# A change to a kernel

A Trainium2 kernel in Tile for eight cores. Each change is traced through the code before it is run; then its result is given, and at the end why.

## The inputs

From the reference program:

~~~python
kernel_name = 'mk_conv_attn_hybrid_d2_conv_nhwc256_5f5611'
~~~

The reference program's inputs, by name, type and shape, before any split over the cores:

~~~text
x: bfloat16 [8, 32, 32, 256]
L0_conv_Wq: bfloat16 [256, 256]
L0_conv_Wk: bfloat16 [256, 256]
L0_conv_Wv: bfloat16 [256, 256]
L0_conv_Wo: bfloat16 [256, 256]
L0_conv_ln_g: bfloat16 [32]
L0_conv_ln_b: bfloat16 [32]
L1_attn_Wk: bfloat16 [256, 256]
L1_attn_Wq: bfloat16 [256, 256]
L1_attn_Wv: bfloat16 [256, 256]
L1_ffn_Wr: bfloat16 [256, 8]
L1_ffn_br: bfloat16 [8]
L1_ffn_W1: bfloat16 [8, 256, 256]
L1_ffn_b1: bfloat16 [8, 256]
L1_ffn_g1: bfloat16 [8, 256]
L1_ffn_be1: bfloat16 [8, 256]
L1_ffn_m1: bfloat16 [8, 256]
L1_ffn_v1: bfloat16 [8, 256]
L1_ffn_W2: bfloat16 [8, 256, 256]
L1_ffn_b2: bfloat16 [8, 256]
L1_ffn_g2: bfloat16 [8, 256]
L1_ffn_be2: bfloat16 [8, 256]
L1_ffn_m2: bfloat16 [8, 256]
L1_ffn_v2: bfloat16 [8, 256]
L1_ffn_Wo: bfloat16 [8, 256, 256]
L1_ffn_bo: bfloat16 [8, 256]
~~~

## The kernel

This version passes the check below.

~~~python
import math
import numpy as np
import ml_dtypes
import concourse.bass as bass
from concourse import mybir
import concourse.libnrt as libnrt
BF = mybir.dt.bfloat16
F32 = mybir.dt.float32
U16 = mybir.dt.uint16
U32 = mybir.dt.uint32
ALU = mybir.AluOpType
ACT = mybir.ActivationFunctionType
AX = mybir.AxisListType
EN = mybir.EngineType
POOL = EN.Pool
GROUPS = [list(range(8))]
NH = 8
MW = 60 * 32
LAG = 2
ZW = 1
KINDS = "CBBCCABB"
LNEXP = "natural_log_exp_and_others"
def input_shard_spec():
    return {"x": (("core_a", "core_b", "hbm"), None, None, None)}
def _bf(a):
    return np.ascontiguousarray(a).astype(ml_dtypes.bfloat16)
def _tables():
    h = np.arange(NH, dtype=np.float64)
    gam = 1.0 - 2.0 ** (-2.0 - 5.0 * h / NH)
    jr = np.arange(4)[:, None, None, None]
    j2 = np.arange(32)[None, :, None, None]
    d1 = (np.arange(60) - 28)[None, None, :, None]
    i2 = np.arange(32)[None, None, None, :]
    dist = (np.abs(d1 - jr) + np.abs(i2 - j2)).reshape(128, MW)
    mask = gam[:, None, None] ** dist[None]
    half = 1.0 / 10000.0 ** np.linspace(0.0, 1.0, 16)
    ang = np.repeat(half, 2)
    i = np.arange(32)
    n = (i[:, None] + i[None, :]).reshape(1024)
    sin = np.sin(n[None, :] * ang[:, None])
    cos = np.cos(n[None, :] * ang[:, None])
    a1 = (gam[:, None, None] ** np.abs(i[:, None] - i[None, :])[None]).sum(-1)
    rs = (a1[:, :, None] * a1[:, None, :]).reshape(NH, 1024)
    qs = 32.0 ** -0.5 / np.sqrt(rs)
    qt = np.zeros((128, 2, 2, 1024))
    for hh in range(NH):
        p = slice(32 * (hh % 4), 32 * (hh % 4) + 32)
        qt[p, hh // 4, 0] = cos * qs[hh][None]
        qt[p, hh // 4, 1] = sin * qs[hh][None]
    kt = np.stack([np.tile(cos, (4, 1)), np.tile(sin, (4, 1))], 1)
    ident = np.eye(128)
    rot = np.zeros((128, 128))
    for m in range(64):
        rot[2 * m + 1, 2 * m] = -1.0
        rot[2 * m, 2 * m + 1] = 1.0
    blk = np.kron(np.eye(4), np.ones((32, 32)))
    cen = np.eye(128) - blk / 32.0
    caus = np.where(np.arange(128)[None, :] > np.arange(128)[:, None], -1.0e30, 0.0)
    cp = np.concatenate([ident, rot, cen, blk / 32.0, caus, np.ones((128, 128))], 1)
    g8 = np.kron(np.eye(16), np.ones((8, 8))) / 8.0
    return _bf(mask), _bf(qt), _bf(kt), _bf(cp), g8.astype(np.float32)
def _drive(*gens):
    live = [[g, n] for g, n in gens]
    while live:
        for ent in list(live):
            for _ in range(ent[1]):
                try:
                    next(ent[0])
                except StopIteration:
                    live.remove(ent)
                    break
def kernel(tc, ins, outs):
    nc = tc.nc
    out = outs[0].rearrange("b h w c -> b (h w) c")
    mask_d, qt_d, kt_d, cp_d, g8_d = _tables()
    mask_d = nc.inline_tensor(mask_d, name="c_mask")
    qt_d = nc.inline_tensor(qt_d, name="c_qt")
    kt_d = nc.inline_tensor(kt_d, name="c_kt")
    cp_d = nc.inline_tensor(cp_d, name="c_pack")
    g8_d = nc.inline_tensor(g8_d, name="c_g8")
    a2_dram = nc.dram_tensor("a2_scratch", (8, 256), BF)
    w_dram = [nc.dram_tensor("w_scratch%d" % i, (8, 512), BF) for i in range(2)]
    from contextlib import ExitStack
    with ExitStack() as st:
        cst = st.enter_context(tc.sbuf_pool(name="cst", bufs=1))
        wk = st.enter_context(tc.sbuf_pool(name="wk", bufs=2))
        sm = st.enter_context(tc.sbuf_pool(name="sm", bufs=2))
        msk_cm = ExitStack()
        msk = msk_cm.enter_context(tc.sbuf_pool(name="msk", bufs=1, side="right"))
        pro_cm = ExitStack()
        pro = pro_cm.enter_context(tc.sbuf_pool(name="pro", bufs=1))
        sml = st.enter_context(tc.psum_pool(name="sml", bufs=2))
        ndp = st.enter_context(tc.psum_pool(name="ndp", bufs=2))
        big_cm = ExitStack()
        big = big_cm.enter_context(tc.psum_pool(name="big", bufs=2))
        st.enter_context(tc.manual_schedule(engines={EN.PE, EN.Activation, EN.DVE}))
        def bigt(shape, dt=F32):
            return big.tile(shape, dt, name="bigt", tag="big")
        def ndt(shape, dt=F32):
            return ndp.tile(shape, dt, name="ndt", tag="ndt")
        def smlt(shape, dt=F32):
            return sml.tile(shape, dt, name="smlt", tag="sml")
        xd = ins["x"].rearrange("b h w c -> (b h w) c").rearrange("(t p) c -> p t c", p=128)
        x_sb = cst.tile([128, 8, 256], BF, name="x_sb")
        cp = cst.tile([128, 6, 128], BF, name="cp")
        cpd = cp_d[:].rearrange("p (a b) -> p a b", a=6)
        nc.scalar.dma_start(out=cp[:, 0:2], in_=cpd[:, 0:2])
        for q in range(2):
            nc.sync.dma_start(out=x_sb[:, 4 * q:4 * q + 4], in_=xd[:, 4 * q:4 * q + 4])
        ident, rot, cen, blk, caus = (cp[:, i] for i in range(5))
        ones = cp[:, 5]
        def wload(name, eng):
            t = (cst if name == "L1_attn_Wv" else pro).tile([128, 2, 256], BF, name="ld_" + name)
            eng.dma_start(out=t[:], in_=ins[name].rearrange("(o p) i -> p o i", p=128))
            return t
        wk0 = wload("L0_conv_Wk", nc.scalar)
        wq0 = wload("L0_conv_Wq", nc.scalar)
        g8 = pro.tile([128, 128], F32, name="g8")
        nc.gpsimd.dma_start(out=g8[:], in_=g8_d[:])
        ktab = pro.tile([128, 2, 1024], BF, name="ktab")
        qtab = pro.tile([128, 2, 2, 1024], BF, name="qtab")
        mask = msk.tile([128, NH, MW], BF, name="mask")
        def tabs(t, d, c):
            nc.sync.dma_start(out=t[:, :, 512 * c:512 * c + 512], in_=d[:, :, 512 * c:512 * c + 512])
        def maskload(h):
            nc.sync.dma_start(out=mask[:, h:h + 2], in_=mask_d[h:h + 2].rearrange("h p c -> p h c"))
        tabs(ktab, kt_d, 0)
        tabs(qtab[:, 0], qt_d[:, 0], 0)
        wv0 = wload("L0_conv_Wv", nc.scalar)
        nc.scalar.dma_start(out=cp[:, 2:6], in_=cpd[:, 2:6])
        maskload(0)
        maskload(2)
        tabs(ktab, kt_d, 1)
        tabs(qtab[:, 1], qt_d[:, 1], 0)
        maskload(4)
        maskload(6)
        tabs(qtab[:, 0], qt_d[:, 0], 1)
        tabs(qtab[:, 1], qt_d[:, 1], 1)
        wo0 = wload("L0_conv_Wo", nc.sync)
        wq1 = wload("L1_attn_Wq", nc.sync)
        wk1 = wload("L1_attn_Wk", nc.sync)
        wv1 = wload("L1_attn_Wv", nc.sync)
        wr1 = cst.tile([128, 2, 8], BF, name="wr1")
        nc.sync.dma_start(out=wr1[:], in_=ins["L1_ffn_Wr"].rearrange("(o p) e -> p o e", p=128))
        lng = pro.tile([2, 32], BF, name="lng")
        nc.gpsimd.dma_start(out=lng[0:1], in_=ins["L0_conv_ln_g"].rearrange("(o p) -> o p", o=1))
        nc.gpsimd.dma_start(out=lng[1:2], in_=ins["L0_conv_ln_b"].rearrange("(o p) -> o p", o=1))
        br = pro.tile([128, 8], BF, name="br")
        nc.gpsimd.dma_start(out=br[:], in_=ins["L1_ffn_br"].rearrange("(o e) -> o e", o=1).broadcast_to([128, 8]))
        names = ["b1", "g1", "be1", "m1", "v1", "b2", "g2", "be2", "m2", "v2", "bo"]
        vec = pro.tile([8, 11, 256], BF, name="vec")
        for i, n in enumerate(names):
            nc.gpsimd.dma_start(out=vec[:, i], in_=ins["L1_ffn_" + n][:, :])
        W1 = cst.tile([128, 8, 2, 256], BF, name="W1")
        W2 = cst.tile([128, 8, 2, 256], BF, name="W2")
        W3 = cst.tile([128, 8, 2, 256], BF, name="W3")
        for t, n in ((W2, "W2"), (W3, "Wo"), (W1, "W1")):
            for q in range(2):
                nc.sync.dma_start(out=t[:, 4 * q:4 * q + 4], in_=ins["L1_ffn_" + n][4 * q:4 * q + 4].rearrange("e (o p) h -> p e o h", p=128))
        eps = cst.tile([128, 2], F32, name="eps")
        nc.vector.memset(eps[:, 0:1], 1e-5)
        nc.vector.memset(eps[:, 1:2], 1e-3)
        nc.scalar.preload_act_table_set(LNEXP)
        def rsqrt(o, i, e, s=1.0):
            p = o.shape[0]
            t = sm.tile([p] + list(o.shape[1:]), F32, name="rs_t")
            nc.scalar.activation(t[:], i, ACT.Ln, bias=eps[:p, e:e + 1], scale=s)
            nc.scalar.activation(o, t[:], ACT.Exp, scale=-0.5)
        zer = cst.tile([128, 128], BF, name="zer")
        nc.vector.memset(zer[:].bitcast(U32), 0)
        xT = []
        bst = sm.tile([128, 2, 2, 6], F32, name="bst")
        mv = sm.tile([128, 2, 2], F32, name="mv")
        for q in range(2):
            xt = ndt([128, 2, 512], BF)
            xT.append(xt)
            for kt in range(2):
                for t in range(4):
                    nc.tensor.transpose(xt[:, kt, 128 * t:128 * t + 128], x_sb[:, 4 * q + t, 128 * kt:128 * kt + 128], ident)
            for kt in range(2):
                nc.vector.bn_stats(bst[:, kt, q], xt[:, kt])
        wq_sb = pro.tile([128, 2, 2, 2, 128], BF, name="wq_sb")
        wk_sb = pro.tile([128, 2, 2, 2, 128], BF, name="wk_sb")
        IR = cp[:, 0:2].rearrange("p a b -> p (a b)")
        for src, dst in ((wk0, wk_sb), (wq0, wq_sb)):
            ps = bigt([128, 2, 2, 256])
            for kt in range(2):
                for o in range(2):
                    nc.tensor.matmul(ps[:, kt, o], src[:, o, 128 * kt:128 * kt + 128], IR, start=True, stop=True)
            nc.scalar.copy(dst[:].rearrange("p a b c d -> p (a b c d)"), ps[:].rearrange("p a b c -> p (a b c)"))
        wps = smlt([128, 512])
        def warm(n):
            for _ in range(n):
                nc.tensor.matmul(wps[:], zer[:], x_sb[:, 0:2].rearrange("p a b -> p (a b)"), start=True, stop=True)
        for kt in range(2):
            nc.vector.bn_aggr(mv[:, kt], bst[:, kt])
            nc.vector.scalar_tensor_tensor(mv[:, kt, 1:2], mv[:, kt, 0:1], mv[:, kt, 0:1], mv[:, kt, 1:2], ALU.mult, ALU.add)
        warm(4)
        gps = smlt([128, 2, 2])
        nc.tensor.matmul(gps[:].rearrange("p a b -> p (a b)"), g8[:], mv[:].rearrange("p a b -> p (a b)"), start=True, stop=True)
        warm(4)
        gv = sm.tile([128, 2], F32, name="gv")
        gst = sm.tile([128, 2, 2], F32, name="gst")
        nc.vector.tensor_copy(gst[:], gps[:])
        for kt in range(2):
            nc.vector.scalar_tensor_tensor(gv[:, kt:kt + 1], gst[:, kt, 0:1], gst[:, kt, 0:1], gst[:, kt, 1:2], ALU.mult, ALU.subtract)
        gr = sm.tile([128, 2], F32, name="gr")
        rsqrt(gr[:], gv[:], 0, -1.0)
        gnm = sm.tile([128, 2], F32, name="gnm")
        nc.vector.scalar_tensor_tensor(gnm[:], gst[:, :, 0], -1.0, gr[:], ALU.mult, ALU.mult)
        xn = [[pro.tile([128, 512], BF, name="xn%d%d" % (kt, c)) for c in range(2)] for kt in range(2)]
        for c in range(2):
            nc.scalar.activation(xn[0][c][:], xT[c][:, 0], ACT.Identity, bias=gnm[:, 0:1], scale=gr[:, 0:1])
            nc.vector.tensor_scalar(xn[1][c][:], xT[c][:, 1], gr[:, 1:2], gnm[:, 1:2], ALU.mult, ALU.add)
        qp = cst.tile([128, 2, 1024], BF, name="qp")
        kp = cst.tile([128, 2, 1024], BF, name="kp")
        def qk_proj(dst, w, tab, hg, c):
            cs = slice(512 * c, 512 * c + 512)
            pb, pa = smlt([128, 512]), smlt([128, 512])
            for v, ps in ((1, pb), (0, pa)):
                for kt in range(2):
                    nc.tensor.matmul(ps[:], w[:, kt, hg, v], xn[kt][c][:], start=kt == 0, stop=kt == 1)
            rb = pro.tile([128, 512], BF, name="rb", bufs=2)
            nc.scalar.copy(rb[:], pb[:])
            ta = pro.tile([128, 512], BF, name="ta", bufs=2)
            nc.vector.tensor_tensor(ta[:], pa[:], tab[:, 0, cs], ALU.mult)
            nc.vector.tensor_tensor(rb[:], rb[:], tab[:, 1, cs], ALU.mult)
            nc.vector.tensor_tensor(dst[:, hg, cs], ta[:], rb[:], ALU.add)
        v_sb = cst.tile([128, 8, 256], BF, name="v_sb")
        def v_proj(j):
            ps = smlt([128, 2, 256])
            for u in range(2):
                for kt in range(2):
                    nc.tensor.matmul(ps[:, u], xn[kt][j // 2][:, 128 * (2 * (j % 2) + u):128 * (2 * (j % 2) + u) + 128], wv_sb[:, kt], start=kt == 0, stop=kt == 1)
            nc.scalar.copy(v_sb[:, 2 * j:2 * j + 2].rearrange("p a b -> p (a b)"), ps[:].rearrange("p a b -> p (a b)"))
        qk_proj(kp, wk_sb, ktab, 0, 0)
        qk_proj(qp, wq_sb, qtab[:, 0], 0, 0)
        wv_sb = pro.tile([128, 2, 256], BF, name="wv_sb")
        ps = smlt([128, 2, 2, 128])
        for kt in range(2):
            for o in range(2):
                nc.tensor.matmul(ps[:, kt, o], wv0[:, o, 128 * kt:128 * kt + 128], cen, start=True, stop=True)
        nc.scalar.copy(wv_sb[:].rearrange("p a b -> p (a b)"), ps[:].rearrange("p a b c -> p (a b c)"))
        for j in range(2):
            v_proj(j)
        def proj():
            v_proj(2)
            qk_proj(kp, wk_sb, ktab, 0, 1)
            yield
            v_proj(3)
            yield
            qk_proj(kp, wk_sb, ktab, 1, 0)
            yield
            qk_proj(qp, wq_sb, qtab[:, 1], 1, 0)
            yield
            qk_proj(kp, wk_sb, ktab, 1, 1)
            yield
            for hg in range(2):
                qk_proj(qp, wq_sb, qtab[:, hg], hg, 1)
                yield
        lgb = cst.tile([128, 2], F32, name="lgb")
        woT = cst.tile([128, 2, 256], BF, name="woT")
        wqkT = pro.tile([128, 2, 2, 256], BF, name="wqkT")
        wqk = cst.tile([128, 2, 256], BF, name="wqk")
        brf = cst.tile([128, 8], F32, name="brf")
        a1 = cst.tile([128, 16], F32, name="a1")
        c1 = cst.tile([128, 16], F32, name="c1")
        nc2 = cst.tile([128, 16], F32, name="nc2")
        cw = cst.tile([8, 256], BF, name="cw")
        a2b = pro.tile([128, 8, 256], BF, name="a2b")
        def prep():
            lrep = pro.tile([2, 4, 32], BF, name="lrep")
            nc.vector.tensor_copy(lrep[:], lng[:].unsqueeze(1).broadcast_to([2, 4, 32]))
            ps = smlt([128, 2])
            nc.tensor.matmul(ps[:], lrep[:].rearrange("p a b -> p (a b)"), cp[:2, 0, 0:2], start=True, stop=True)
            nc.vector.tensor_copy(lgb[:], ps[:])
            nc.vector.tensor_copy(brf[:], br[:])
            ps = smlt([128, 2, 2, 128])
            for o in range(2):
                for i in range(2):
                    nc.tensor.matmul(ps[:, i, o], wo0[:, o, 128 * i:128 * i + 128], ident, start=True, stop=True)
            nc.vector.tensor_copy(woT[:].rearrange("p a b -> p (a b)"), ps[:].rearrange("p a b c -> p (a b c)"))
            yield
            for n, src in enumerate((wq1, wk1)):
                ps = smlt([128, 2, 2, 128])
                for o in range(2):
                    for i in range(2):
                        nc.tensor.matmul(ps[:, i, o], src[:, o, 128 * i:128 * i + 128], ident, start=True, stop=True)
                nc.vector.tensor_copy(wqkT[:, n].rearrange("p a b -> p (a b)"), ps[:].rearrange("p a b c -> p (a b c)"))
                yield
            ps = smlt([128, 2, 256])
            for ct in range(2):
                for ht in range(2):
                    nc.tensor.matmul(ps[:, ct], wqkT[:, 0, ht, 128 * ct:128 * ct + 128], wqkT[:, 1, ht], start=ht == 0, stop=ht == 1)
            nc.vector.tensor_scalar(wqk[:].rearrange("p a b -> p (a b)"), ps[:].rearrange("p a b -> p (a b)"), 1.0 / 16.0, None, ALU.mult)
            yield
            V = {n: vec[:, i] for i, n in enumerate(names)}
            aff = pro.tile([8, 4, 256], F32, name="aff")
            tv = pro.tile([8, 2, 256], F32, name="tv")
            for l in range(2):
                s = str(l + 1)
                rsqrt(tv[:, 0], V["v" + s], 1)
                nc.vector.tensor_tensor(aff[:, 2 * l], tv[:, 0], V["g" + s], ALU.mult)
                nc.vector.tensor_tensor(tv[:, 1], V["b" + s], V["m" + s], ALU.subtract)
                nc.vector.tensor_tensor(tv[:, 1], tv[:, 1], aff[:, 2 * l], ALU.mult)
                nc.vector.tensor_tensor(aff[:, 2 * l + 1], tv[:, 1], V["be" + s], ALU.add)
                yield
            a2bf = pro.tile([8, 256], BF, name="a2bf")
            nc.vector.tensor_copy(a2bf[:], aff[:, 2])
            nc.sync.dma_start(out=a2_dram[:, :], in_=a2bf[:])
            nc.sync.dma_start(out=a2b[:].rearrange("p a b -> p (a b)"), in_=a2_dram[:, :].rearrange("e k -> (e k)").rearrange("(o n) -> o n", o=1).broadcast_to([128, 2048]))
            idf = pro.tile([8, 8], F32, name="idf")
            nc.vector.tensor_copy(idf[:], cp[:8, 0, :8])
            ps = smlt([128, 4, 2, 8])
            for v in range(4):
                for k in range(2):
                    nc.tensor.transpose(ps[:, v, k], aff[:, v, 128 * k:128 * k + 128], idf[:])
            nc.vector.tensor_copy(a1[:], ps[:, 0].rearrange("p a b -> p (a b)"))
            nc.vector.tensor_copy(c1[:], ps[:, 1].rearrange("p a b -> p (a b)"))
            nc.vector.tensor_scalar(nc2[:], ps[:, 3].rearrange("p a b -> p (a b)"), -1.0, None, ALU.mult)
            c2bf = pro.tile([128, 16], BF, name="c2bf")
            nc.vector.tensor_copy(c2bf[:], ps[:, 3].rearrange("p a b -> p (a b)"))
            yield
            c2d = pro.tile([128, 16, 8], BF, name="c2d")
            nc.vector.memset(c2d[:], 0.0)
            for e in range(8):
                for k in range(2):
                    nc.vector.tensor_copy(c2d[:, 2 * e + k, e:e + 1], c2bf[:, 8 * k + e:8 * k + e + 1])
            yield
            ps = smlt([8, 256])
            for e in range(8):
                for k in range(2):
                    nc.tensor.matmul(ps[:], c2d[:, 2 * e + k], W3[:, e, k], start=(e == 0 and k == 0), stop=(e == 7 and k == 1))
            nc.vector.tensor_tensor(cw[:], ps[:], V["bo"], ALU.add)
            yield
            for k in range(2):
                nc.gpsimd.tensor_tensor(W2[:, :, k], W2[:, :, k], a2b[:], ALU.mult)
                yield
        GT = [None, None]
        def retention():
            units = [(ih, hg, jt) for ih in range(2) for hg in range(2) for jt in range(8)]
            pas, nd, late_abs, nrm = {}, {}, [], {}
            todo = []
            def tail(ih, hg):
                num, den = nd.pop((ih, hg))
                nb = wk.tile([128, 512], BF, name="nb")
                nc.scalar.copy(nb[:], num[:])
                dc = wk.tile([128, 512], BF, name="dc", bufs=1)
                nc.vector.tensor_scalar(dc[:], den[:], 1.0, 50000.0, ALU.max, ALU.min)
                yield
                sq = wk.tile([128, 2, 512], BF, name="sq", bufs=1)
                nc.vector.tensor_tensor(sq[:, 0], nb[:], nb[:], ALU.mult)
                nc.scalar.activation(sq[:, 1], dc[:], ACT.Square, scale=math.sqrt(1e-5))
                yield
                vps = smlt([128, 512])
                nc.tensor.matmul(vps[:], blk, sq[:, 0], start=True, stop=False)
                nc.tensor.matmul(vps[:], blk, sq[:, 1], start=False, stop=True)
                lt = wk.tile([128, 512], BF, name="lt", bufs=1)
                lf = wk.tile([128, 512], F32, name="lf", bufs=1)
                nc.scalar.activation(lf[:], vps[:], ACT.Ln)
                nc.scalar.activation(lt[:], lf[:], ACT.Exp, scale=-0.5)
                yield
                nc.vector.tensor_tensor(nb[:], nb[:], lt[:], ALU.mult)
                nrm[hg] = nb
                yield
                if hg:
                    gt = wk.tile([128, 2, 512], BF, name="gt")
                    for g in range(2):
                        nc.scalar.activation(gt[:, g], nrm[g][:], ACT.Gelu, bias=lgb[:, 1:2], scale=lgb[:, 0:1])
                    nc.scalar.preload_act_table_set(LNEXP)
                    GT[ih] = gt
            for idx in range(len(units) + LAG):
                old = idx - LAG
                if old >= 0:
                    oih, ohg, ojt = units[old]
                    if ojt == 0:
                        nd[oih, ohg] = ndt([128, 512]), ndt([128, 512])
                    num, den = nd[oih, ohg]
                    opas = pas.pop(old)
                S = []
                if idx < len(units):
                    ih, hg, jt = units[idx]
                for u in range(2):
                    if idx < len(units):
                        S.append(bigt([128, 2, 512]))
                        for _ in range(ZW if u else 0):
                            nc.tensor.matmul(S[u][:, 0], zer[:], qp[:, hg, 512 * ih:512 * ih + 512], start=True, stop=True)
                        for h in (2 * u, 2 * u + 1):
                            nc.tensor.matmul(S[u][:, h % 2], kp[32 * h:32 * h + 32, hg, 128 * jt:128 * jt + 128], qp[32 * h:32 * h + 32, hg, 512 * ih:512 * ih + 512], start=True, stop=True, tile_position=(32 * h, 0))
                    if old >= 0:
                        for h in range(4):
                            sl = slice(512 * (h % 2), 512 * (h % 2) + 512)
                            if u == 0:
                                hh = 4 * ohg + h
                                nc.tensor.matmul(num[32 * h:32 * h + 32], v_sb[:, ojt, 32 * hh:32 * hh + 32], opas[h // 2][0][:, sl], start=ojt == 0, stop=ojt == 7, tile_position=(0, 32 * h))
                            else:
                                nc.tensor.matmul(den[32 * h:32 * h + 32], ones[:, 0:32], opas[h // 2][1][:, sl], start=ojt == 0, stop=ojt == 7, tile_position=(0, 32 * h))
                if idx < len(units):
                    o = (16 * ih - 4 * jt + 28) * 32
                    mine, absn = [], []
                    for u in range(2):
                        P = wk.tile([128, 1024], BF, name="P", bufs=6)
                        A = wk.tile([128, 1024], BF, name="A", bufs=6)
                        mine.append((P, A))
                        M = mask[:, 4 * hg + 2 * u:4 * hg + 2 * u + 2, o:o + 512]
                        P3 = P[:].rearrange("p (a b) -> p a b", a=2)
                        kind = KINDS[(2 * idx + u) % len(KINDS)]
                        if kind == "A":
                            nc.vector.tensor_tensor(P3, S[u][:], M, ALU.mult)
                        else:
                            Sb = wk.tile([128, 2, 512], BF, name="Sb", bufs=3)
                            nc.scalar.copy(Sb[:], S[u][:])
                            (nc.gpsimd if kind == "C" else nc.vector).tensor_tensor(P3, Sb[:], M, ALU.mult)
                        (absn if kind == "C" else late_abs).append((P, A))
                    for P, A in late_abs:
                        nc.vector.tensor_scalar(A[:].bitcast(U16), P[:].bitcast(U16), 0x7FFF, None, ALU.bitwise_and)
                    late_abs = absn
                    pas[idx] = mine
                else:
                    for P, A in late_abs:
                        nc.vector.tensor_scalar(A[:].bitcast(U16), P[:].bitcast(U16), 0x7FFF, None, ALU.bitwise_and)
                    late_abs = []
                if old >= 0 and ojt == 7:
                    todo.append(tail(oih, ohg))
                if todo:
                    try:
                        next(todo[0])
                    except StopIteration:
                        todo.pop(0)
                yield
            while todo:
                try:
                    next(todo[0])
                    yield
                except StopIteration:
                    todo.pop(0)
        yT = cst.tile([128, 2, 1024], BF, name="yT")
        v1 = cst.tile([128, 8, 256], BF, name="v1")
        def layernorm(src, yb, nt):
            bs = sm.tile([128, nt, 6], F32, name="ln_bs")
            m = sm.tile([128, nt, 2], F32, name="ln_mv")
            for t in range(nt):
                nc.vector.bn_stats(bs[:, t], src[:, t])
            for t in range(nt):
                nc.vector.bn_aggr(m[:, t], bs[:, t])
            yield
            r = sm.tile([128, nt], F32, name="ln_r")
            rsqrt(r[:], m[:, :, 1], 0)
            yield
            for t in range(nt):
                nc.vector.tensor_scalar(yb[:, t], src[:, t], m[:, t, 0:1], r[:, t:t + 1], ALU.subtract, ALU.mult)
        T2 = [None, None]
        Y2 = [None, None]
        WB = [None, None]
        WT = [None, None]
        def chain(ih):
            gt = GT[ih]
            t1 = ch.tile([128, 4, 256], F32, name="t1", bufs=1)
            for q in range(2):
                ps = smlt([128, 2, 256])
                for u in range(2):
                    t = 2 * q + u
                    for k in range(2):
                        nc.tensor.matmul(ps[:, u], gt[:, k, 128 * t:128 * t + 128], woT[:, k], start=k == 0, stop=k == 1)
                nc.vector.tensor_tensor(t1[:, 2 * q:2 * q + 2], ps[:], x_sb[:, 4 * ih + 2 * q:4 * ih + 2 * q + 2], ALU.add)
                yield
            y = ch.tile([128, 4, 256], BF, name="y", bufs=1)
            yield from layernorm(t1, y, 4)
            yield
            ps = smlt([128, 2, 512], BF)
            for t in range(4):
                for k in range(2):
                    nc.tensor.transpose(ps[:, k, 128 * t:128 * t + 128], y[:, t, 128 * k:128 * k + 128], ident)
            nc.scalar.copy(yT[:, :, 512 * ih:512 * ih + 512], ps[:])
            yield
            G = ch.tile([128, 2, 512], BF, name="G", bufs=1)
            for m in range(2):
                ps = smlt([128, 512])
                for k in range(2):
                    nc.tensor.matmul(ps[:], wqk[:, k, 128 * m:128 * m + 128], yT[:, k, 512 * ih:512 * ih + 512], start=k == 0, stop=k == 1)
                nc.scalar.copy(G[:, m], ps[:])
            yield
            for q in range(2):
                ps = smlt([128, 2, 256])
                for u in range(2):
                    t = 4 * ih + 2 * q + u
                    for k in range(2):
                        nc.tensor.matmul(ps[:, u], yT[:, k, 128 * t:128 * t + 128], wv1[:, k], start=k == 0, stop=k == 1)
                nc.scalar.copy(v1[:, 4 * ih + 2 * q:4 * ih + 2 * q + 2], ps[:])
                yield
            t2 = ch.tile([128, 4, 256], F32, name="t2", bufs=2)
            T2[ih] = t2
            for t in range(4):
                tt = 4 * ih + t
                n = 128 * (tt + 1)
                cs = [(c, min(512, n - c)) for c in range(0, n, 512)]
                pss = []
                mx = sm.tile([128, 2], F32, name="mx")
                for ci, (c, w) in enumerate(cs):
                    ps = (ndt if ih else smlt)([128, 512])
                    pss.append(ps)
                    last = c + w == n
                    for k in range(2):
                        nc.tensor.matmul(ps[:, :w], G[:, k, 128 * t:128 * t + 128], yT[:, k, c:c + w], start=k == 0, stop=(k == 1 and not last))
                    if last:
                        nc.tensor.matmul(ps[:, w - 128:w], ident, caus, start=False, stop=True)
                    nc.vector.tensor_reduce(mx[:, ci:ci + 1], ps[:, :w], AX.X, ALU.max, negate=True)
                if len(cs) > 1:
                    nc.vector.tensor_tensor(mx[:, 0:1], mx[:, 0:1], mx[:, 1:2], ALU.min)
                yield
                pe = ch.tile([128, 1024], BF, name="pe", bufs=2)
                rsum = sm.tile([128, 2], F32, name="rsum")
                for ci, (c, w) in enumerate(cs):
                    nc.scalar.activation(pe[:, c:c + w], pss[ci][:, :w], ACT.Exp, bias=mx[:, 0:1], accum_out=rsum[:, ci:ci + 1])
                if len(cs) > 1:
                    nc.vector.tensor_tensor(rsum[:, 0:1], rsum[:, 0:1], rsum[:, 1:2], ALU.add)
                yield
                pt = smlt([128, 8, 128], BF)
                for s in range(tt + 1):
                    nc.tensor.transpose(pt[:, s], pe[:, 128 * s:128 * s + 128], ident)
                pT = ch.tile([128, 8, 128], BF, name="pT", bufs=2)
                (nc.scalar.copy if ih else nc.vector.tensor_copy)(pT[:, :tt + 1], pt[:, :tt + 1])
                yield
                ri = sm.tile([128, 1], F32, name="ri")
                nc.vector.reciprocal(ri[:], rsum[:, 0:1])
                po = smlt([128, 256])
                for s in range(tt + 1):
                    nc.tensor.matmul(po[:], pT[:, s], v1[:, s], start=s == 0, stop=s == tt)
                nc.vector.scalar_tensor_tensor(t2[:, t], po[:], ri[:], t1[:, t], ALU.mult, ALU.add)
                yield
            y2 = ch.tile([128, 4, 256], BF, name="y", bufs=1)
            yield from layernorm(t2, y2, 4)
            yield
            ps = smlt([128, 2, 512], BF)
            for t in range(4):
                for k in range(2):
                    nc.tensor.transpose(ps[:, k, 128 * t:128 * t + 128], y2[:, t, 128 * k:128 * k + 128], ident)
            y2T = ch.tile([128, 2, 512], BF, name="y2T", bufs=2)
            Y2[ih] = y2T
            nc.scalar.copy(y2T[:], ps[:])
            yield
            ps = smlt([128, 4, 8])
            for t in range(4):
                for k in range(2):
                    nc.tensor.matmul(ps[:, t], y2T[:, k, 128 * t:128 * t + 128], wr1[:, k], start=k == 0, stop=k == 1)
            lg = sm.tile([128, 32], F32, name="lg")
            nc.vector.tensor_scalar(lg[:], ps[:].rearrange("p a b -> p (a b)"), 0.125, None, ALU.mult)
            la = cst.tile([128, 8, 32], F32, name="la%d" % ih)
            with tc.collective(replica_groups=GROUPS, shared_outs=[la[:]], sems=1) as cc:
                inc = cc.remote_dma_broadcast_einops(la[:], lg[:], remote_sem=cc.sems[0], repeat="R p f -> S p R f")
                cc.wait_inc(cc.sems[0], inc, acquire=[la[:]])
            yield
            ls = sm.tile([128, 4, 8], F32, name="ls")
            nc.vector.tensor_reduce(ls[:].rearrange("p a b -> p (a b)"), la[:].rearrange("p r f -> p f r"), AX.X, ALU.add)
            nc.vector.tensor_tensor(ls[:], ls[:], brf[:].unsqueeze(1).broadcast_to([128, 4, 8]), ALU.add)
            m4 = sm.tile([128, 4], F32, name="m4")
            nc.vector.tensor_reduce(m4[:], ls[:], AX.X, ALU.max)
            nc.vector.tensor_tensor(ls[:], ls[:], m4[:].unsqueeze(2).broadcast_to([128, 4, 8]), ALU.subtract)
            nc.scalar.activation(ls[:], ls[:], ACT.Exp)
            nc.vector.tensor_reduce(m4[:], ls[:], AX.X, ALU.add)
            nc.vector.reciprocal(m4[:], m4[:])
            wb = sm.tile([128, 4, 8], BF, name="wb")
            nc.vector.tensor_tensor(wb[:], ls[:], m4[:].unsqueeze(2).broadcast_to([128, 4, 8]), ALU.mult)
            yield
            ps = smlt([8, 512], BF)
            for t in range(4):
                nc.tensor.transpose(ps[:, 128 * t:128 * t + 128], wb[:, t], ident)
            wT = sm.tile([8, 512], BF, name="wT")
            WT[ih] = wT
            nc.vector.tensor_copy(wT[:], ps[:])
            nc.sync.dma_start(out=w_dram[ih][:, :], in_=wT[:])
            wbc = ch.tile([128, 8, 512], BF, name="wbc", bufs=1)
            WB[ih] = wbc
            nc.sync.dma_start(out=wbc[:].rearrange("p a b -> p (a b)"), in_=w_dram[ih][:, :].rearrange("e t -> (e t)").rearrange("(o n) -> o n", o=1).broadcast_to([128, 4096]))
            yield
        def send(ob, o0, nt):
            evp = ev[:, :, o0 % 4:o0 % 4 + nt]
            with tc.collective(replica_groups=GROUPS, shared_outs=[evp], sems=1, stream="gather", alternate_barrier_sems=True) as cc:
                total = 0
                for arm in tc.SwitchCoreId([POOL]):
                    r = arm.logical % 8
                    if r:
                        dst = libnrt.logical_to_physical_core_id(arm.logical - r, arm.node_id_4)
                        d = libnrt.PhysicalAddress.from_phys(dst)
                        m = libnrt.get_dma_mask_from_physical(arm.pa.phys, dst)
                        if arm < 8:
                            total += bin(m).count("1")
                        cc.remote_dma(evp[:, r], ob, remote_sem=cc.sems[0], pid=d.pnc, routing_id=d.rid, dma_engine_mask=m)
                    else:
                        cc.wait_entry_barrier(synchronizes=[evp])
                for arm in tc.SwitchCoreId([POOL]):
                    if arm.logical % 8 == 0:
                        cc.wait_inc(cc.sems[0], total, acquire=[evp])
            for r in range(8):
                (nc.sync if r % 2 else nc.scalar).dma_start(out=out[r, 128 * o0:128 * (o0 + nt)].rearrange("(t p) c -> p t c", p=128), in_=evp[:, r] if r else ob)
        def ffn(ih):
            y2T, wbc, wT, t2 = Y2[ih], WB[ih], WT[ih], T2[ih]
            H1 = {}
            h2 = late.tile([128, 8, 2, 512], BF, name="h2")
            for i in range(11):
                if i < 8:
                    e = i
                    H1[e] = late.tile([128, 2, 512], BF, name="h1", bufs=4)
                    for m in range(2):
                        ps = fpt([128, 512])
                        for k in range(2):
                            nc.tensor.matmul(ps[:], W1[:, e, k, 128 * m:128 * m + 128], y2T[:, k], start=k == 0, stop=k == 1)
                        c = 8 * m + e
                        nc.scalar.activation(H1[e][:, m], ps[:], ACT.Relu, bias=c1[:, c:c + 1], scale=a1[:, c:c + 1])
                    yield
                if i < 3:
                    continue
                e = i - 3
                for m in range(2):
                    ps = fpt([128, 512])
                    for k in range(2):
                        nc.tensor.matmul(ps[:], W2[:, e, k, 128 * m:128 * m + 128], H1[e][:, k], start=k == 0, stop=k == 1)
                    c = 8 * m + e
                    nc.vector.scalar_tensor_tensor(h2[:, e, m], ps[:], nc2[:, c:c + 1], wbc[:, e], ALU.max, ALU.mult)
                yield
            ob = late.tile([128, 4, 256], BF, name="ob")
            for t in range(4):
                ps = fpt([128, 256])
                for e in range(8):
                    for k in range(2):
                        nc.tensor.matmul(ps[:], h2[:, e, k, 128 * t:128 * t + 128], W3[:, e, k], start=(e == 0 and k == 0), stop=False)
                nc.tensor.matmul(ps[:], wT[:, 128 * t:128 * t + 128], cw[:], start=False, stop=True)
                nc.vector.tensor_tensor(ob[:, t], ps[:], t2[:, t], ALU.add)
                yield
                if ih and t % 2:
                    send(ob[:, t - 1:t + 1], 4 * ih + t - 1, 2)
            if not ih:
                send(ob[:], 0, 4)
            yield
        def seq(*fs):
            for f in fs:
                yield from f
        def lazy(f, i):
            yield from f(i)
        ret = retention()
        side = seq(proj(), prep())
        for _ in side:
            next(ret)
        while GT[0] is None:
            next(ret)
        pro_cm.close()
        ch = st.enter_context(tc.sbuf_pool(name="ch", bufs=1, reuse_waits="tile"))
        ev = ch.tile([128, 8, 4, 256], BF, name="ev")
        nc.gpsimd.memset(ev[:].rearrange("p a b c -> p (a b c)").bitcast(U32), 0)
        c0 = chain(0)
        _drive((ret, 1), (c0, 2))
        msk_cm.close()
        big_cm.close()
        fp = st.enter_context(tc.psum_pool(name="fp", bufs=4, reuse_waits="tile"))
        def fpt(shape, dt=F32):
            return fp.tile(shape, dt, name="fpt", tag="fpt")
        late = st.enter_context(tc.sbuf_pool(name="late", bufs=1, side="right", reuse_waits="tile"))
        _drive((chain(1), 1), (ffn(0), 1))
        _drive((ffn(1), 1))
~~~

## The check

Each version is built for the chip and then run in the instruction-level simulator with its race detector on. The run must end, and the outputs must be finite and agree with the reference within bounds. A version can fail by a data race, a semaphore race, a deadlock, NaN or inf, wrong values, a read of memory that it has not written, or a refusal by the build. The simulator fills memory that was never written with NaN and refuses most reads of bytes that still belong to an earlier tile. Tile gives a tile its slot at its first write; tiles of one tag take their slots in the order in which the code first writes them, while other ready work may be reordered; a deadlock over slots is found when the kernel is built. The race detector takes semaphore waits and drains, with what follows from them, as order. Queue order serves between TensorE's matmuls and transposes, except in the row-tile case below; on another engine it does not order a compute instruction's write after an earlier compute instruction's read, whatever the distance. It also counts as data races, when nothing orders them, two engines on one PSUM bank and 32-partition quadrant, reads included; two matmuls from different row tiles of one tiling mode into one bank and quadrant; and two Pool instructions in which different Q7 cores both read or both write the same 16 partitions, the cores being counted from each operand's start partition. A wait on an engine's compute instruction covers its earlier compute instructions. Most reads of SBUF or PSUM bytes last written under another tensor's name are refused, padding included.

## Change 1, to the kernel above

~~~diff
--- before.py
+++ after.py
@@ -16,9 +16,9 @@
 GROUPS = [list(range(8))]
 NH = 8
 MW = 60 * 32
-LAG = 2
+LAG = 4
 ZW = 1
-KINDS = "CBBCCABB"
+KINDS = "CBBCBACB"
 LNEXP = "natural_log_exp_and_others"
 def input_shard_spec():
     return {"x": (("core_a", "core_b", "hbm"), None, None, None)}
@@ -338,90 +338,78 @@
                 yield
         GT = [None, None]
         def retention():
-            units = [(ih, hg, jt) for ih in range(2) for hg in range(2) for jt in range(8)]
-            pas, nd, late_abs, nrm = {}, {}, [], {}
-            todo = []
-            def tail(ih, hg):
-                num, den = nd.pop((ih, hg))
-                nb = wk.tile([128, 512], BF, name="nb")
-                nc.scalar.copy(nb[:], num[:])
-                dc = wk.tile([128, 512], BF, name="dc", bufs=1)
+            units = [(iq, hg, jt) for iq in range(4) for hg in range(2) for jt in range(8)]
+            pas, nd, absq, todo = {}, {}, [], []
+            def tail(iq, hg):
+                num, den = nd.pop((iq, hg))
+                if iq % 2 == 0 and hg == 0:
+                    GT[iq // 2] = wk.tile([128, 2, 512], BF, name="gt"), []
+                gt, ready = GT[iq // 2]
+                qs = slice(256 * (iq % 2), 256 * (iq % 2) + 256)
+                nb = gt[:, hg, qs]
+                nc.scalar.copy(nb, num[:])
+                dc = wk.tile([128, 256], BF, name="dc", bufs=1)
                 nc.vector.tensor_scalar(dc[:], den[:], 1.0, 50000.0, ALU.max, ALU.min)
                 yield
-                sq = wk.tile([128, 2, 512], BF, name="sq", bufs=1)
-                nc.vector.tensor_tensor(sq[:, 0], nb[:], nb[:], ALU.mult)
+                sq = wk.tile([128, 2, 256], BF, name="sq", bufs=1)
+                nc.vector.tensor_tensor(sq[:, 0], nb, nb, ALU.mult)
                 nc.scalar.activation(sq[:, 1], dc[:], ACT.Square, scale=math.sqrt(1e-5))
                 yield
-                vps = smlt([128, 512])
+                vps = smlt([128, 256])
                 nc.tensor.matmul(vps[:], blk, sq[:, 0], start=True, stop=False)
                 nc.tensor.matmul(vps[:], blk, sq[:, 1], start=False, stop=True)
-                lt = wk.tile([128, 512], BF, name="lt", bufs=1)
-                lf = wk.tile([128, 512], F32, name="lf", bufs=1)
+                lt = wk.tile([128, 256], BF, name="lt", bufs=1)
+                lf = wk.tile([128, 256], F32, name="lf", bufs=1)
                 nc.scalar.activation(lf[:], vps[:], ACT.Ln)
                 nc.scalar.activation(lt[:], lf[:], ACT.Exp, scale=-0.5)
                 yield
-                nc.vector.tensor_tensor(nb[:], nb[:], lt[:], ALU.mult)
-                nrm[hg] = nb
-                yield
-                if hg:
-                    gt = wk.tile([128, 2, 512], BF, name="gt")
-                    for g in range(2):
-                        nc.scalar.activation(gt[:, g], nrm[g][:], ACT.Gelu, bias=lgb[:, 1:2], scale=lgb[:, 0:1])
+                nc.vector.tensor_tensor(nb, nb, lt[:], ALU.mult)
+                yield
+                if hg and iq % 2:
+                    nc.scalar.activation(gt[:], gt[:], ACT.Gelu, bias=lgb[:, 1:2], scale=lgb[:, 0:1])
                     nc.scalar.preload_act_table_set(LNEXP)
-                    GT[ih] = gt
-            for idx in range(len(units) + LAG):
+                    ready.append(1)
+            n = len(units)
+            for idx in range(n + LAG):
                 old = idx - LAG
+                if idx < n:
+                    iq, hg, jt = units[idx]
+                    S = bigt([128, 4, 256])
+                    for _ in range(ZW):
+                        nc.tensor.matmul(S[:, 0:2].rearrange("p a b -> p (a b)"), zer[:], qp[:, hg, 0:512], start=True, stop=True)
+                    for h in range(4):
+                        nc.tensor.matmul(S[:, h], kp[32 * h:32 * h + 32, hg, 128 * jt:128 * jt + 128], qp[32 * h:32 * h + 32, hg, 256 * iq:256 * iq + 256], start=True, stop=True, tile_position=(32 * h, 0))
                 if old >= 0:
-                    oih, ohg, ojt = units[old]
+                    oiq, ohg, ojt = units[old]
                     if ojt == 0:
-                        nd[oih, ohg] = ndt([128, 512]), ndt([128, 512])
-                    num, den = nd[oih, ohg]
-                    opas = pas.pop(old)
-                S = []
-                if idx < len(units):
-                    ih, hg, jt = units[idx]
-                for u in range(2):
-                    if idx < len(units):
-                        S.append(bigt([128, 2, 512]))
-                        for _ in range(ZW if u else 0):
-                            nc.tensor.matmul(S[u][:, 0], zer[:], qp[:, hg, 512 * ih:512 * ih + 512], start=True, stop=True)
-                        for h in (2 * u, 2 * u + 1):
-                            nc.tensor.matmul(S[u][:, h % 2], kp[32 * h:32 * h + 32, hg, 128 * jt:128 * jt + 128], qp[32 * h:32 * h + 32, hg, 512 * ih:512 * ih + 512], start=True, stop=True, tile_position=(32 * h, 0))
-                    if old >= 0:
-                        for h in range(4):
-                            sl = slice(512 * (h % 2), 512 * (h % 2) + 512)
-                            if u == 0:
-                                hh = 4 * ohg + h
-                                nc.tensor.matmul(num[32 * h:32 * h + 32], v_sb[:, ojt, 32 * hh:32 * hh + 32], opas[h // 2][0][:, sl], start=ojt == 0, stop=ojt == 7, tile_position=(0, 32 * h))
-                            else:
-                                nc.tensor.matmul(den[32 * h:32 * h + 32], ones[:, 0:32], opas[h // 2][1][:, sl], start=ojt == 0, stop=ojt == 7, tile_position=(0, 32 * h))
-                if idx < len(units):
-                    o = (16 * ih - 4 * jt + 28) * 32
-                    mine, absn = [], []
-                    for u in range(2):
-                        P = wk.tile([128, 1024], BF, name="P", bufs=6)
-                        A = wk.tile([128, 1024], BF, name="A", bufs=6)
-                        mine.append((P, A))
-                        M = mask[:, 4 * hg + 2 * u:4 * hg + 2 * u + 2, o:o + 512]
-                        P3 = P[:].rearrange("p (a b) -> p a b", a=2)
-                        kind = KINDS[(2 * idx + u) % len(KINDS)]
-                        if kind == "A":
-                            nc.vector.tensor_tensor(P3, S[u][:], M, ALU.mult)
-                        else:
-                            Sb = wk.tile([128, 2, 512], BF, name="Sb", bufs=3)
-                            nc.scalar.copy(Sb[:], S[u][:])
-                            (nc.gpsimd if kind == "C" else nc.vector).tensor_tensor(P3, Sb[:], M, ALU.mult)
-                        (absn if kind == "C" else late_abs).append((P, A))
-                    for P, A in late_abs:
-                        nc.vector.tensor_scalar(A[:].bitcast(U16), P[:].bitcast(U16), 0x7FFF, None, ALU.bitwise_and)
-                    late_abs = absn
-                    pas[idx] = mine
-                else:
-                    for P, A in late_abs:
-                        nc.vector.tensor_scalar(A[:].bitcast(U16), P[:].bitcast(U16), 0x7FFF, None, ALU.bitwise_and)
-                    late_abs = []
+                        nd[oiq, ohg] = ndt([128, 256]), ndt([128, 256])
+                    num, den = nd[oiq, ohg]
+                    P, A = pas.pop(old)
+                    for h in range(4):
+                        hh = 4 * ohg + h
+                        nc.tensor.matmul(num[32 * h:32 * h + 32], v_sb[:, ojt, 32 * hh:32 * hh + 32], P[:, h], start=ojt == 0, stop=ojt == 7, tile_position=(0, 32 * h))
+                    for h in range(4):
+                        nc.tensor.matmul(den[32 * h:32 * h + 32], ones[:, 0:32], A[:, h], start=ojt == 0, stop=ojt == 7, tile_position=(0, 32 * h))
+                if idx < n:
+                    o = (8 * iq - 4 * jt + 28) * 32
+                    P = wk.tile([128, 4, 256], BF, name="P", bufs=LAG + 2)
+                    A = wk.tile([128, 4, 256], BF, name="A", bufs=LAG + 2)
+                    pas[idx] = P, A
+                    M = mask[:, 4 * hg:4 * hg + 4, o:o + 256]
+                    kind = KINDS[idx % len(KINDS)]
+                    if kind == "A":
+                        nc.vector.tensor_tensor(P[:], S[:], M, ALU.mult)
+                    else:
+                        Sb = wk.tile([128, 4, 256], BF, name="Sb", bufs=4)
+                        nc.scalar.copy(Sb[:], S[:])
+                        (nc.gpsimd if kind == "C" else nc.vector).tensor_tensor(P[:], Sb[:], M, ALU.mult)
+                    absq.append((idx + (LAG - 1 if kind == "C" else 0), P, A))
+                for ent in [e for e in absq if e[0] <= idx]:
+                    absq.remove(ent)
+                    P, A = (x[:].rearrange("p a b -> p (a b)").bitcast(U16) for x in ent[1:])
+                    nc.vector.tensor_scalar(A, P, 0x7FFF, None, ALU.bitwise_and)
                 if old >= 0 and ojt == 7:
-                    todo.append(tail(oih, ohg))
+                    todo.append(tail(oiq, ohg))
                 if todo:
                     try:
                         next(todo[0])
@@ -454,7 +442,7 @@
         WB = [None, None]
         WT = [None, None]
         def chain(ih):
-            gt = GT[ih]
+            gt = GT[ih][0]
             t1 = ch.tile([128, 4, 256], F32, name="t1", bufs=1)
             for q in range(2):
                 ps = smlt([128, 2, 256])
@@ -641,14 +629,14 @@
         side = seq(proj(), prep())
         for _ in side:
             next(ret)
-        while GT[0] is None:
+        while GT[0] is None or not GT[0][1]:
             next(ret)
         pro_cm.close()
         ch = st.enter_context(tc.sbuf_pool(name="ch", bufs=1, reuse_waits="tile"))
         ev = ch.tile([128, 8, 4, 256], BF, name="ev")
         nc.gpsimd.memset(ev[:].rearrange("p a b c -> p (a b c)").bitcast(U32), 0)
         c0 = chain(0)
-        _drive((ret, 1), (c0, 2))
+        _drive((ret, 1), (c0, 1))
         msk_cm.close()
         big_cm.close()
         fp = st.enter_context(tc.psum_pool(name="fp", bufs=4, reuse_waits="tile"))
~~~

### Trace

1. The diff, hunk by hunk.
 - Constants: `LAG` goes from 2 to 4 and `KINDS` is reordered. These set the distance from score to value matmul and the engine for the mask multiply.
 - `units` becomes 4 query quarters of 256 × 2 head groups × 8 key tiles, 64 units in all.
 - `tail`: `nb` is now a slice of a `gt` tile of `wk`; `dc`, `sq`, `lt`, `lf` and `vps` are halved; one in-place Gelu covers `gt[:]`; `ready` marks completion.
 - Loop body: one `S = bigt([128, 4, 256])` per unit replaces two `bigt([128, 2, 512])`. `num`/`den` become `[128, 256]`, `P`/`A` become `[128, 4, 256]` with `LAG + 2` buffers, `Sb` has 4 buffers, and `absq` delays the absolute value.
 - `chain`: `gt = GT[ih][0]`.
 - Driver: the wait loop also tests `GT[0][1]`, and `c0` is stepped once per trip instead of twice.

2. Constants, `units` and the mask window. The offset is `o = (8 * iq - 4 * jt + 28) * 32`. First unit: (0-0+28)*32 = 896. At iq=0, jt=7: 0. At iq=3, jt=0: 52*32 = 1664, and 1664+256 = 1920 = `MW`. A quarter is 8 image rows of 32 pixels, so the step of 8 per `iq` matches the table. In bounds throughout.

3. Are projections written before use? `side` gives 18 steps, each before one `next(ret)`. Unit 4 (jt=4) needs `kp` group 0 half 1, written in side step 1. Units 8 to 15 need `kp` and `qp` group 1, from steps 3, 4 and 5. Unit 32 (iq=2) needs `qp` half 1, from steps 6 and 7. The zero matmul reads `qp[:, hg, 0:512]`, half 0 of a group already written. Nothing here is read unwritten.

4. `P`, `A` and `absq`. `LAG + 2` = 6 buffers of 4*256*2 = 2048 bytes, the same as 6 of 1024 bf16 before. Unit 0 is "C": due index 0+3 = 3, so `A` is written at the end of trip 3, and the value matmuls read it in trip 4 (`old` = 0). Unit 1 is "B": `A` is written in trip 1. Unit 62 is "C" (62%8 = 6): due 65, read in trip 66. Unit 63 is "B". Is an `A` slot starved? At most units idx-4 to idx are live, five of six, and a slot is first needed again by the seventh written `A`. All earlier readers are issued by then, so no cycle forms.

5. Space. `wk` loses two `nb` buffers of 1 KiB and half of `dc`, `sq`, `lt` and `lf`; it gains one 2 KiB `Sb`. The total shrinks. In PSUM, `sml` takes 2 banks, `ndp` 2 (a `[128, 256]` F32 tile is padded to a bank) and `big` 2 tiles of 4 KiB, which is 4 banks. That makes 8, as before.

6. `num` and `den` slots. `ndp` has two buffers and each group takes both. Group (0,0) ends with `ojt == 7` in trip 11, and `tail` runs its first step in that trip, copying `num` and clamping `den`. Group (0,1) allocates in trip 12. The release is issued before the reuse. The value matmuls use column tiles `(0, 32 * h)` with the full 128 rows, so heads land in separate quadrants and no row tiles differ.

7. `tail` and `gt`. The hg=0 tail of quarter 0 creates `gt`; quarters 0 and 1 with both groups write all four [hg, half] pieces in place. Each tail finishes well within the 8 trips before the next. The Gelu runs in the fourth tail, after which `ready` is appended. The driver loop needs `GT[0][1]`, so `chain(0)` starts after the Gelu is issued. `GT[1]` is filled before `chain(1)` because `_drive((ret, 1), (c0, 1))` exhausts `ret`. `wk` has two `gt` buffers for two tiles. Clean.

8. The score matmuls and their banks:
`nc.tensor.matmul(S[:, h], kp[32 * h:...], qp[32 * h:...], start=True, stop=True, tile_position=(32 * h, 0))`.
`S` is `[128, 4, 256]` F32: 1024 bytes per head per partition. Head 0 takes bytes 0-1023, head 1 1024-2047, head 2 2048-3071, head 3 3072-4095. A bank is 2048 bytes, so heads 0 and 1 share the first bank and heads 2 and 3 the second. Before, `S[u]` was `[128, 2, 512]`: 2048 bytes per head, so four heads had four banks.

9. Is the shared bank ordered? Head 0 runs at row tile 0 and head 1 at row tile 32, both 32 rows by 128 output columns: one tiling mode, different row tiles, all four quadrants of the same bank. The two are adjacent in the PE stream, with no other engine's result between them, so nothing makes the second wait for completion of the first. The Trainium skill, on PSUM, states that different row tiles may not access one bank at the same time, that software must synchronise them, and that a measured pair raised `PSUM_COLLISION`. Distinct columns do not help, as the collision goes by bank and quadrant.

10. Could Tile supply the order? Its bank tracking gives two TensorE instructions queue order only, which is not enough across row tiles; a separate PSUM tile per row tile is what keeps them apart. Here all four heads write one tile. The detector takes queue order between TensorE's matmuls and transposes except across row tiles of one tiling mode in one bank and quadrant. The tensor engine's page in the Trainium skill says row-tiled matmuls overlap, with starts about 4 ns apart. Nothing closes the question: the pair races on unit 0, and heads 2 and 3 repeat it in the second bank.

11. The zero matmul also writes the first bank, `S[:, 0:2]`, 512 columns over the full 128 rows. It is another tiling mode from the heads, so the row-tile rule does not name that pair. Values are unaffected by flags: every score matmul is a lone `start=True` that overwrites its own columns.

12. Remaining places. `nc.vector.tensor_tensor(P[:], S[:], M, ...)` for "A" reads one PSUM and one SBUF input, which is legal. The Pool multiply reads `Sb` and the mask from SBUF, each operand from partition 0. In `chain`, `smlt` tiles held over a yield number one, while `tail` takes one within a step, so two buffers suffice.

13. Weighing. Space, slots, mask offsets and first writes all hold. The one fault is that heads of different row tiles write one bank and quadrant back to back, certain in every unit from the first. The forecast is a data race reported in the score matmuls.

Verdict before the run: it fails with a data race (chance of passing: 4 in 100).

### Result

The version failed with a data race.

~~~text
concourse.bass_interp.WorkerRaceCondition: Worker process crashed during simulation: 1 (exit code 1), 2 (exit code 1), 3 (exit code 1), 4 (exit code 1), 5 (exit code 1), 6 (exit code 1), 7 (exit code 1), 8 (exit code 1)
Worker 1 raised bass_rust.PsumBankConflict: PSUM bank conflict (core 0): PE WRITE(bigt_337) and the earlier PE WRITE(bigt_337) both use PSUM bank 4, partitions 0-31, and nothing orders them: the earlier instruction is PE instruction #125 and engine PE is only synchronized with PE instructions through #113. PSUM collision: two Tensor Engine matmuls from different row tiles (stationary operands at SBUF partitions 0 and 32, tiling mode 32x128) write the same PSUM bank quadrant (partitions 0-127 and 0-127) without ordering. The PE array runs different row tiles of one tiling mode concurrently; on  [cut]
Prior Instruction I-339 :  PE Matmult out=[dt.float32@bigt_337_set:[[1024, 128], [1, 256]]] in=[dt.bfloat16@qp_261_set:[[2048, 32], [1, 256]], dt.bfloat16@kp_262_set:[[2048, 32], [1, 128]]] start_tensor_calc=True stop_tensor_calc=True tile_size=(32, 128) tile_position=(0, 0) ldweights=False  layer=timed_kernel
Current Instruction I-340 :  PE Matmult out=[dt.float32@bigt_337_set+256:[[1024, 128], [1, 256]]] in=[dt.bfloat16@qp_261_set+65536:[[2048, 32], [1, 256]], dt.bfloat16@kp_262_set+65536:[[2048, 32], [1, 128]]] start_tensor_calc=True stop_tensor_calc=True tile_size=(32, 128) tile_position=(32, 0) ldweights=False  layer=timed_kernel
Prior Instruction Traceback:
File "kernel.py", line 631, in kernel
next(ret)
File "kernel.py", line 381, in retention
nc.tensor.matmul(S[:, h], kp[32 * h:32 * h + 32, hg, 128 * jt:128 * jt + 128], qp[32 * h:32 * h + 32, hg, 256 * iq:256 * iq + 256], start=True, stop=True, tile_position=(32 * h, 0))
~~~

## Trying a fix

Step 9 found it: `bigt_337` at offset 0 is head 0, I-339, stationary partition 0; offset 256 is head 1, I-340, partition 32. Both mode 32x128 writes use bank 4 unordered. Each row tile needs its own bank, including heads 2 and 3.

~~~diff
--- before.py
+++ after.py
@@ -93,5 +93,5 @@
         ndp = st.enter_context(tc.psum_pool(name="ndp", bufs=2))
         big_cm = ExitStack()
-        big = big_cm.enter_context(tc.psum_pool(name="big", bufs=2))
+        big = big_cm.enter_context(tc.psum_pool(name="big", bufs=1))
         st.enter_context(tc.manual_schedule(engines={EN.PE, EN.Activation, EN.DVE}))
         def bigt(shape, dt=F32):
@@ -375,9 +375,9 @@
                 if idx < n:
                     iq, hg, jt = units[idx]
-                    S = bigt([128, 4, 256])
+                    S = bigt([128, 4, 512])
                     for _ in range(ZW):
-                        nc.tensor.matmul(S[:, 0:2].rearrange("p a b -> p (a b)"), zer[:], qp[:, hg, 0:512], start=True, stop=True)
+                        nc.tensor.matmul(S[:, 0], zer[:], qp[:, hg, 0:512], start=True, stop=True)
                     for h in range(4):
-                        nc.tensor.matmul(S[:, h], kp[32 * h:32 * h + 32, hg, 128 * jt:128 * jt + 128], qp[32 * h:32 * h + 32, hg, 256 * iq:256 * iq + 256], start=True, stop=True, tile_position=(32 * h, 0))
+                        nc.tensor.matmul(S[:, h, 0:256], kp[32 * h:32 * h + 32, hg, 128 * jt:128 * jt + 128], qp[32 * h:32 * h + 32, hg, 256 * iq:256 * iq + 256], start=True, stop=True, tile_position=(32 * h, 0))
                 if old >= 0:
                     oiq, ohg, ojt = units[old]
@@ -399,8 +399,8 @@
                     kind = KINDS[idx % len(KINDS)]
                     if kind == "A":
-                        nc.vector.tensor_tensor(P[:], S[:], M, ALU.mult)
+                        nc.vector.tensor_tensor(P[:], S[:, :, 0:256], M, ALU.mult)
                     else:
                         Sb = wk.tile([128, 4, 256], BF, name="Sb", bufs=4)
-                        nc.scalar.copy(Sb[:], S[:])
+                        nc.scalar.copy(Sb[:], S[:, :, 0:256])
                         (nc.gpsimd if kind == "C" else nc.vector).tensor_tensor(P[:], Sb[:], M, ALU.mult)
                     absq.append((idx + (LAG - 1 if kind == "C" else 0), P, A))
~~~

Each head starts at a multiple of 2048 bytes, hence in its own bank. One 8 KiB buffer keeps `big` at four banks and PSUM at eight. Each reuse waits for a copy or multiply issued in the preceding trip, so no slot cycle appears; the projection tiles fit too. Only written columns are read. The four-bank tile and a second fault in the reordered tail or chain remain modest risks. Chance of passing: 85 in 100.

The patched version passed the check.

The pass confirms that one bank per head removes the reported race, and heads 2 and 3 run clean too; the patched version was not run on a chip. The patch cures the fault. With `bufs=1` it gives up the overlap of one unit's scores with reads of the previous tile, and the scores use only half of each bank. "Each reuse waits for a copy or multiply issued in the preceding trip" fails for unit 0, which follows the weight copies.

## Why change 1 failed

The rule that decides is the one on the Trainium skill's PSUM page: different row tiles may not write one bank at once. The original kernel was protected by `[128, 2, 512]`, 2048 bytes per head and so one bank per head.

A chip would be harmed: that page gives error 1004 measured at 4 or more fp32 columns per matmul, and these have 256.

The trace in hindsight. The forecast was right, and steps 8 and 9 decided it. Step 10 is too narrow where it says "a separate PSUM tile per row tile is what keeps them apart": the original `S[u]` tile held two heads, from two row tiles, and separate banks kept them apart. The result settles whether queue order covers neighbouring row tiles: it does not. The second pair in step 10, heads 2 and 3, was not reached in the failing run, which stopped at the first. The patched version separates both pairs within one tile and passes. It also keeps a zero matmul ahead of head 0 in one bank, which agrees with step 11.

To carry over. When each head's slice of a score tile shrinks under row-tiled matmuls, recompute bytes per head against the 2048-byte bank, and check that all matmuls of one tiling mode that share a bank and quadrant with nothing to order them come from one row tile.
